# A change to a kernel

A Trainium2 kernel in Tile. Each change is traced through the code before it is run; then its result is given, and at the end why.

## The inputs

From the reference program:

~~~python
kernel_name = 'mk_decoder_preln_d2_seqx_r4_3a4373'
~~~

The reference program's inputs, by name, type and shape:

~~~text
x: float32 [16, 112, 256]
ctx_1024: float32 [16, 375, 256]
L0_attn_Wq: float32 [256, 256]
L0_attn_bq: float32 [256]
L0_attn_Wk: float32 [256, 256]
L0_attn_bk: float32 [256]
L0_attn_Wv: float32 [256, 256]
L0_attn_bv: float32 [256]
L0_attn_Wo: float32 [256, 256]
L0_attn_bo: float32 [256]
L0_xattn_W_Q: float32 [256, 256]
L0_xattn_b_Q: float32 [256]
L0_xattn_W_K: float32 [256, 256]
L0_xattn_b_K: float32 [256]
L0_xattn_W_V: float32 [256, 256]
L0_xattn_b_V: float32 [256]
L0_xattn_W_O: float32 [256, 256]
L0_xattn_b_O: float32 [256]
L0_ffn_gate_w: float32 [256, 16]
L0_ffn_gate_b: float32 [16]
L0_ffn_shared_wg: float32 [256, 128]
L0_ffn_shared_wu: float32 [256, 128]
L0_ffn_shared_wd: float32 [128, 256]
L0_ffn_experts_wg: float32 [16, 256, 128]
L0_ffn_experts_wu: float32 [16, 256, 128]
L0_ffn_experts_wd: float32 [16, 128, 256]
L1_attn_W_qkv: float32 [256, 3072]
L1_attn_W_out: float32 [1024, 256]
L1_xattn_g1: float32 [256]
L1_xattn_b1: float32 [256]
L1_xattn_g2: float32 [256]
L1_xattn_b2: float32 [256]
L1_xattn_Wq: float32 [256, 512]
L1_xattn_Wkv: float32 [256, 1024]
L1_xattn_Wout: float32 [512, 256]
L1_xattn_bout: float32 [256]
L1_ffn_router_w: float32 [256, 8]
L1_ffn_router_b: float32 [8]
L1_ffn_w_c_fc: float32 [8, 256, 1024]
L1_ffn_b_c_fc: float32 [8, 1, 1024]
L1_ffn_w_gate: float32 [8, 256, 1024]
L1_ffn_b_gate: float32 [8, 1, 1024]
L1_ffn_w_c_proj: float32 [8, 1024, 256]
L1_ffn_b_c_proj: float32 [8, 1, 256]
~~~

## The kernel

This version passes the check below. Parts that the changes do not touch are left out, as marked.

~~~python
from contextlib import ExitStack
import numpy as np
import concourse.bass as bass
import concourse.tile as tile
from concourse import mybir
from concourse._compat import with_exitstack
F32 = mybir.dt.float32
U32 = mybir.dt.uint32
AF = mybir.ActivationFunctionType
ALU = mybir.AluOpType
AX = mybir.AxisListType
PSUM = bass.MemoryType.PSUM
DRAM = bass.MemoryType.DRAM
B, L, D = 16, 112, 256
S = 375
KC = 125
NKC = S // KC
NT = B * L
E0 = 16
BLK = 128
NB0 = (2 * NT + E0 * (BLK - 1)) // BLK
NB_MEAN = 2 * NT // BLK + E0 // 2
E1, CAP, HF = 8, 33, 1024
HB = B // 2
P0 = 12
PB = CAP - P0
NA, NL = P0 * B, PB * B
RANKS = 4
EPS_LN = 1e-5
EPS_Z = 1e-6
BIG = 1e30
def _constants():
    p = np.arange(128)
    idx = (np.float32(np.pi / 2) * np.arange(1, L + 1, dtype=np.float32) / np.float32(L)).astype(np.float32)
    sin, cos = np.sin(idx), np.cos(idx)
    tok = np.zeros((128, 2), np.float32)
    tok[:L, 0], tok[:L, 1] = sin, cos
    both = 14.0 * (tok[:L].astype(np.float64) @ tok[:L].astype(np.float64).T)
    comp = np.zeros((128, L))
    comp[:L] = both
    sums = np.zeros((128, 2))
    sums[:L, 0] = both.sum(axis=0)
    sums[:L, 1] = 1 / tok[:L].astype(np.float64).sum(axis=1)
    half = np.arange(8)
    block = np.concatenate(
        [p[:, None] // 16 == np.arange(128)[None, :] // 16, p[:, None] // 16 == half[None, :]], axis=1
    )
    rows = lambda r: np.broadcast_to(np.asarray(r, np.float32)[None, :], (128, len(r)))
    parts = {
        "ident": np.eye(128),
        "tok": tok,
        "block": block,
        "comp": comp,
        "sums": sums,
        "one16": (p[:, None] % 32 == 16),
        "none_id": 2 * NT + p[:, None],
        "before": p[:, None] < np.arange(L)[None, :],
        "ones": np.ones((128, 128)),
# ... lines 59 to 65 stand in the diff
                & ((p[:, None] + 128 * i) // E0 < np.arange(B * E0)[None, :] // E0)
                for i in range(2)
            ],
            axis=1,
        ),
        "same": p[:, None] % E0 == np.arange(E0)[None, :],
        "full": rows(BLK * np.arange(NT // BLK)),
        "lower": rows((np.arange(E0)[None, :] < np.arange(E0)[:, None]).ravel()),
        "io_blk": rows(np.arange(NB0)),
        "row_id": 2 * p[:, None] + np.concatenate([2 * L * np.arange(B) + k for k in range(2)])[None, :],
    }
    at, out, o = {}, [], 0
    for name, a in parts.items():
        at[name] = (o, a.shape[1])
        out.append(np.asarray(a, np.float32))
        o += a.shape[1]
    return np.ascontiguousarray(np.concatenate(out, axis=1)), at
CONSTS, CONST_AT = _constants()
@with_exitstack
def tile_decoder(ctx: ExitStack, tc: tile.TileContext, t: dict, out: bass.AP):
    nc = tc.nc
    def pool(stack, name, bufs, **kw):
        return stack.enter_context(tc.tile_pool(name=name, bufs=bufs, **kw))
    cp = pool(ctx, "const", 1)
    xp = pool(ctx, "x", 1)
    sm = pool(ctx, "small", 3)
    wp = pool(ctx, "w", 1)
    banks = pool(ctx, "ps", 8, space=PSUM, reuse_waits="tile")
    dr = pool(ctx, "dram", 1, space=DRAM)
    def bank():
        return banks.tile([128, 512], F32, tag="B", name="pT")
    mm = nc.tensor.matmul
    def mm_sum(o, terms):
        for i, (l, r) in enumerate(terms):
            mm(o, l, r, start=(i == 0), stop=(i == len(terms) - 1))
    def bcast(ap, n):
        return ap.unsqueeze(len(ap.shape)).to_broadcast(list(ap.shape) + [n])
    def over(ap, n):
        return ap.unsqueeze(1).to_broadcast([ap.shape[0], n, ap.shape[1]])
    x = xp.tile([L, B, D], F32, tag="x", name="x_res")
    xnT = xp.tile([128, 2, NT], F32, tag="xnT", name="xnT")
    call = cp.tile([128, CONSTS.shape[1]], F32, tag="call", name="call")
    early = CONST_AT["before"][0]
    nc.scalar.dma_start(call[:, :early], t["consts"][:, :early])
# ... lines 110 to 114 left out
    def const(name, p=128):
        o, n = CONST_AT[name]
        return call[:p, o : o + n]
    ident = const("ident")
    ones = const("ones")
# ... lines 120 to 125 left out
    def load_w(at, parts):
        views, o = [], at
        for w in parts:
# ... lines 129 to 131 left out
            views.append(v)
# ... lines 133 to 184 left out
    def normed(dst, src, mv, r):
        nc.vector.tensor_scalar(dst, src, mv, r, ALU.subtract, ALU.mult)
    def rstd_pow(r, var):
        nc.gpsimd.tensor_scalar(r, var, EPS_LN, None, ALU.add)
        nc.gpsimd.tensor_tensor(r, r, power[: r.shape[0], : r.shape[1]], ALU.pow)
    def norm_one(lp, b, keep=None, affine=None, dst=None):
        if keep is None:
# ... lines 192 to 195 left out
        xn = lp.tile([L, D], F32, tag="xn", name="xn", bufs=2) if dst is None else dst
        stats_of(mv, x[:, b, :])
        rstd_pow(r, mv[:, 1:2])
        normed(xn, x[:, b, :], mv[:, 0:1], r)
        if affine is not None:
            mv2 = sm.tile([L, 2], F32, tag="nmv", name="nmv", bufs=4)
            r2 = sm.tile([L, 1], F32, tag="nr", name="nr", bufs=4)
            stats_of(mv2, xn)
            rstd_pow(r2, mv2[:, 1:2])
            normed(xn, xn, mv2[:, 0:1], r2)
        def to_xnT():
            pt = bank()
            for c in range(2):
                nc.tensor.transpose(pt[:, c * L : (c + 1) * L], xn[:, c * 128 : (c + 1) * 128], ident[:L, :L])
            if affine is None:
# ... lines 211 to 225 left out
    def top_two(lp, v, n, rev):
        nb = v.shape[1]
        bn = lambda name: lp.tile([L, nb, n], F32, tag=f"tt_{name}", name=name, bufs=1)
        b1 = lambda name: lp.tile([L, nb], F32, tag=f"tt_{name}", name=name, bufs=1)
        got = []
        cur = v
        for k in range(2):
            m, at, oh = b1(f"m{k}"), b1(f"at{k}"), bn(f"oh{k}")
            eq = bn("eq")
            nc.vector.tensor_reduce(m, cur, AX.X, ALU.max)
            nc.vector.tensor_tensor(eq, cur, bcast(m, n), ALU.is_equal)
            nc.vector.tensor_tensor(eq, eq, over(rev, nb), ALU.mult)
            nc.vector.tensor_reduce(at, eq, AX.X, ALU.max)
            nc.vector.tensor_tensor(oh, eq, bcast(at, n), ALU.is_equal)
            got.append((oh, m))
            if k == 0:
                cur = bn("rest")
                nc.vector.scalar_tensor_tensor(
# ... lines 244 to 247 left out
                    ALU.mult,
                    ALU.add,
# ... lines 250 to 272 left out
    def empty_rows():
        nc.gpsimd.memset(fill, 0.0)
        nc.gpsimd.tensor_copy(fill[:, D : D + 1], const("none_id"))
# ... lines 276 to 278 left out
    def swiglu(sp, pg, pu, n):
        sg = sp.tile([128, n], F32, tag=f"sg{n}", name="sg", bufs=3)
        nc.scalar.activation(sg, pg, AF.Silu)
        nc.vector.tensor_tensor(sg, sg, pu, ALU.mult)
        return sg
    AHEAD = (0, 4, 8, 12)
# ... lines 285 to 294 left out
    def norm_ahead(i):
        for j in range(NKC):
            n = AHEAD[i] * NKC + j
            normed(acxs[i][:, j, :], acxs[i][:, j, :], cmv[:, n, 0:1], cr[:, n : n + 1])
# ... lines 299 to 344 left out
    def take(n):
        for _ in range(n):
            ahead.pop(0)()
# ... lines 348 to 351 left out
    one16 = const("one16")
    kz, qz, va, mx = [], [], [], []
    def x0_buffers(p):
        i = len(kz)
        one = lambda shape, name: p.tile(shape, F32, tag=f"{name}{i}", name=f"{name}{i}")
        kz.append(one([128, NQ, S], "kz"))
        qz.append(one([128, NQ, L], "qz"))
        va.append(one([KC, NKC, 16, 32], "va"))
        mx.append(one([L, NQ, 4, 32], "mx"))
# ... lines 361 to 384 left out
    def prep_q(b):
# ... lines 386 to 393 left out
        for hf in range(2):
            nc.vector.tensor_scalar(
                qn[:, hf, :], pq[:, hf * L : (hf + 1) * L], vec(hf), 0.25, ALU.add, ALU.mult
# ... lines 397 to 406 left out
    def prep_v(b):
        cT = cTs.pop(b)
        for j in range(NKC):
            pv = bank()
            mm_sum(pv[:KC, :D], [(cT[:, c, j * KC : (j + 1) * KC], xwv[:, c, :]) for c in range(2)])
            nc.vector.tensor_tensor(
# ... lines 413 to 415 left out
                ALU.add,
            )
    x0_buffers(e0)
    with ExitStack() as ph:
        lp = pool(ph, "a0", 2)
# ... lines 421 to 427 left out
        tok, block = const("tok", L), const("block")
        heads = lambda a: a.rearrange("p (f h) -> p f h", f=2)
        qks, vas, v2s, qss, qfs, kvs, outs, mvs, xns = ({} for _ in range(9))
# ... lines 431 to 442 left out
        def norm0(b):
            mv, r = mvs.pop(b)
            xns[b] = lp.tile([L, D], F32, tag="xn", name="xn", bufs=3)
            normed(xns[b], x[:, b, :], mv[:, 0:1], r)
            nc.gpsimd.tensor_add(x[:, b, :], x[:, b, :], bo2[:, 0, :])
        def norm0_T(b):
            xn = xns.pop(b)
            pt = bank()
            for c in range(2):
                nc.tensor.transpose(pt[:, c * L : (c + 1) * L], xn[:, c * 128 : (c + 1) * 128], ident[:L, :L])
            nc.scalar.copy(xnT[:, :, b * L : (b + 1) * L], pt[:, : 2 * L].rearrange("p (c l) -> p c l", l=L))
        def project0(b):
# ... lines 455 to 460 left out
            nc.vector.tensor_tensor(qkf, pqk[:L, :], bqkv[:, 0:2, :].rearrange("p i d -> p (i d)"), ALU.add)
# ... lines 462 to 464 left out
            nc.vector.tensor_tensor(va, pv[:L, :D], bqkv[:, 2, :], ALU.add)
            nc.gpsimd.tensor_tensor(qk, qk, bcast(top, 16), ALU.subtract)
            nc.scalar.activation(qkf, qkf, AF.Exp)
            qks[b], vas[b] = qk, va
        def by_place(b):
# ... lines 470 to 475 left out
            nc.vector.tensor_reduce(tot, qk[:, 16:, :], AX.X, ALU.add)
            nc.vector.reciprocal(tot, tot)
            rs = sm.tile([L, 2, 16], F32, tag="a0rs", name="rs", bufs=2)
            nc.vector.tensor_tensor(rs, bcast(tok, 16), over(tot, 2), ALU.mult)
            v2 = lp.tile([L, 2, 2, 136], F32, tag="v2", name="v2")
            nc.scalar.copy(v2[:, :, :, 128:], rs.rearrange("p s (f h) -> p f s h", f=2))
            for s, e in enumerate((nc.vector, nc.gpsimd)):
                e.tensor_tensor(
                    v2[:, :, s, :128].rearrange("p f (h m) -> p f h m", m=16),
                    va.rearrange("p (f h m) -> p f h m", f=2, m=16),
                    bcast(heads(rs[:, s, :]), 16),
                    ALU.mult,
                )
            qss[b], v2s[b] = qs, v2
        def features(b):
            qs, v2, qk = qss.pop(b), v2s.pop(b), qks.pop(b)
# ... lines 492 to 500 left out
            for f in range(2):
# ... lines 502 to 509 left out
                nc.vector.tensor_tensor(
                    kv[:, f, :, :136], pk[:, :272].rearrange("p (s n) -> p s n", s=2), over(block, 2), ALU.mult
                )
            qfs[b] = qf
        def branches(b):
            qf, kv, va = qfs.pop(b), kv2[b % 2], vas.pop(b)
# ... lines 516 to 518 left out
            mm(pc[:L, :D], const("comp", L), va, start=True, stop=True)
            o3 = po[:L, :288].rearrange("p (f n) -> p f n", n=144)
            sums = const("sums", L)
# ... lines 522 to 524 left out
            zt = o3[:, :, 128:136]
            nc.vector.tensor_scalar(sq, o3[:, :, 136:], sums[:, 1:2], None, ALU.mult)
            nc.vector.scalar_tensor_tensor(zs[0], sq, EPS_Z, zt, ALU.mult, ALU.max)
            nc.vector.scalar_tensor_tensor(zs[1], sq, sums[:, 0:1], zt, ALU.mult, ALU.add)
            nc.vector.reciprocal(z, z)
# ... lines 530 to 533 left out
            nc.vector.tensor_tensor(
                a[:, 0, :].rearrange("p (f h m) -> p f h m", f=2, m=16),
                o3[:, :, :128].rearrange("p f (h m) -> p f h m", m=16),
                bcast(heads(sh[:, 0, :]), 16),
                ALU.mult,
            )
            nc.vector.tensor_tensor(
                a[:, 1, :].rearrange("p (h m) -> p h m", m=16),
                pc[:L, :D].rearrange("p (h m) -> p h m", m=16),
                bcast(sh[:, 1, :], 16),
                ALU.mult,
# ... lines 545 to 547 left out
        def out_T0(b):
            a = outs.pop(b)
# ... lines 550 to 594 left out
    with ExitStack() as ph:
        lp = pool(ph, "x0", 2)
# ... lines 597 to 609 left out
        mvs, xns = {}, {}
# ... lines 611 to 616 left out
        def norm(b, dst=None):
            mv, r = mvs.pop(b)
            xn = lp.tile([L, D], F32, tag="xn", name="xn", bufs=2) if dst is None else dst
            normed(xn, x[:, b, :], mv[:, 0:1], r)
            xns[b] = xn
        def norm_T(b):
            xn = xns.pop(b)
            pt = bank()
            for c in range(2):
                nc.tensor.transpose(pt[:, c * L : (c + 1) * L], xn[:, c * 128 : (c + 1) * 128], ident[:L, :L])
# ... lines 627 to 630 left out
        def scores(b, g):
            ps = [bank() for _ in range(4)]
# ... lines 633 to 639 left out
        def shifted(b, g):
# ... lines 641 to 643 left out
            nc.vector.tensor_tensor(qm, pm[:, :L], qz[b % 2][:, g, :], ALU.add)
            return qm
        def weights(b, g, qm):
            pw = [bank() for _ in range(4)]
# ... lines 648 to 658 left out
            for i in range(4):
                nc.scalar.activation(pr[:, i, :], pw[i][:KC, : NKC * L], AF.Exp)
# ... lines 661 to 676 left out
        def divide(b):
            oq = oqs.pop(b)
# ... lines 679 to 683 left out
            nc.vector.reciprocal(rd, p3[:, :, 16])
            o = lp.tile([L, D], F32, tag="o", name="o")
            nc.vector.tensor_tensor(
                o.rearrange("p (h d) -> p h d", d=16), p3[:, :, :16], bcast(rd, 16), ALU.mult
            )
            os_[b] = o
        def out_T(b):
            o = os_.pop(b)
# ... lines 692 to 701 left out
        def logits(b):
            pl = bank()
            mm_sum(pl[:L, :E0], [(xT(c, b), gate_w[:, c, :]) for c in range(2)])
            nc.vector.tensor_tensor(lg[:, b, :], pl[:L, :E0], gate_b, ALU.add)
# ... lines 706 to 715 left out
        with tc.manual_schedule(engines={E.PE, E.DVE, E.Pool, E.SP}):
# ... lines 717 to 737 left out
            for n, (b, g) in enumerate(quads):
# ... lines 739 to 753 left out
                if b:
# ... lines 755 to 760 left out
                    if g == 3:
                        out_proj(b - 1, oT.pop(b - 1))
# ... lines 763 to 781 left out
                if behind is not None:
# ... lines 783 to 801 left out
    with ExitStack() as ph:
        lp = pool(ph, "f0", 2)
# ... lines 804 to 826 left out
        kap.append(pool(ph, "ahead", 2))
        with tc.manual_schedule(engines={mybir.EngineType.PE, mybir.EngineType.DVE}):
            lgf = lg.rearrange("p b n -> p (b n)")
            nc.scalar.activation(lgf, lgf, AF.Exp, scale=-1.0)
            nc.vector.tensor_scalar(lgf, lgf, 1.0, None, ALU.add)
            nc.vector.reciprocal(lgf, lgf)
            (oh0, v0), (oh1, v1) = top_two(l1, lg, E0, const("rev16", L))
            flat = lambda a: a.rearrange("p b n -> p (b n)")
            both = one([L, B * E0], "both")
            nc.vector.tensor_add(both, flat(oh0), flat(oh1))
# ... lines 837 to 847 left out
            later = const("later").rearrange("p (i n) -> p i n", i=2)
            mm_sum(
                pr[:L, : B * E0],
                [(const("before", L), both)] + [(cnt[:, i, :], later[:, i, :]) for i in range(2)],
            )
            pn = bank()
            mm_sum(pn[:L, :E0], [(cnt[:, i, :], const("same")) for i in range(2)])
            tot = one([L, B], "tot")
            meta = one([L, 2, B, 2], "meta")
            nc.vector.tensor_add(tot, v0, v1)
            nc.vector.reciprocal(tot, tot)
            nc.vector.tensor_copy(meta[:, :, :, 0], const("row_id", L).rearrange("p (k b) -> p k b", k=2))
            for k, v in enumerate((v0, v1)):
# ... lines 861 to 865 left out
            nc.vector.tensor_tensor(
                nt, over(const("full", L), E0), bcast(pn[:L, :E0], NT // BLK), ALU.is_lt
            )
            nb, sb, end = one([L, E0], "nb"), one([L, E0], "sb"), one([L, E0], "end")
            nc.vector.tensor_reduce(nb, nt, AX.X, ALU.add)
            lo = one([L, E0, E0], "lo")
            nc.vector.tensor_tensor(
                lo, const("lower", L).rearrange("p (e f) -> p e f", f=E0), over(nb, E0), ALU.mult
            )
            nc.vector.tensor_reduce(sb, lo, AX.X, ALU.add)
            pos = one([L, B, E0], "pos")
            nc.vector.scalar_tensor_tensor(
                pos, over(sb, B), float(BLK), pr[:L, : B * E0].rearrange("p (b n) -> p b n", n=E0), ALU.mult, ALU.add
            )
            slots = []
            for k, o in enumerate((oh0, oh1)):
                at, su = one([L, B], f"at{k}"), l1.tile([L, B], U32, tag=f"su{k}", name=f"su{k}")
                nc.vector.tensor_tensor(o, o, pos, ALU.mult)
                nc.vector.tensor_reduce(at, o, AX.X, ALU.add)
                nc.vector.tensor_copy(su, at)
                slots.append(su)
            nc.vector.tensor_add(end, sb, nb)
            eb = l1.tile([1, NB0, E0], F32, tag="eb", name="eb")
            nc.vector.tensor_tensor(
                eb, over(end[:1], NB0), bcast(const("io_blk", 1), E0), ALU.is_le
            )
            ebs = l1.tile([1, NB0], F32, tag="ebs", name="ebs")
            nc.vector.tensor_reduce(ebs, eb, AX.X, ALU.add)
            nc.vector.tensor_scalar(ebs, ebs, float(E0 - 1), 768.0, ALU.min, ALU.mult)
# ... lines 895 to 898 left out
            def scatter(group, dst, at, src):
# ... lines 900 to 905 left out
                tc.declare_no_dep(i, group=group, reason="rows of their own")
                tc.add_to_no_dep_group(group, i)
                names[group].append(i.name)
            def after_all(group, i):
                for n in names[group]:
                    tc.add_manual_dep(
                        i.ins, n, mybir.DependencyInfo(mybir.DependencyClass.Sync, mybir.DependencyReason.DATA), reason="rows"
                    )
            def rows_to(k, g):
                for b in range(4 * g, 4 * g + 4):
                    scatter("xg", xg, slots[k][:, b : b + 1], xrow[:, b, :])
# ... lines 917 to 925 left out
        with tc.manual_schedule(engines={mybir.EngineType.PE, mybir.EngineType.DVE}):
            xbs, xTs, cols, acts, aTs = {}, {}, {}, {}, {}
            def fetch(j):
                if j < stop:
# ... lines 930 to 933 left out
                    if j in (12, 17, 22):
                        with tc.issue_after(got.ins):
                            w_qkv.extend(load_w(2 * WR + 2048 * i, [t["L1_attn_W_qkv"][i]]))
# ... lines 937 to 942 left out
            def up(j):
                cols[j] = nc.tensor.value_load(ebi[0:1, j : j + 1], min_val=0, max_val=(E0 - 1) * 768)
                xt = xTs.pop(j)
# ... lines 946 to 951 left out
            def turn_act(j):
                pt = bank()
                nc.tensor.transpose(pt[:, :BLK], acts.pop(j), ident)
                aTs[j] = lp.tile([128, BLK], F32, tag="aT", name="aT", bufs=3)
                nc.scalar.copy(aTs[j], pt[:, :BLK])
            def down(j):
                xb = xbs.pop(j)
                po = bank()
                mm(po[:, :D], aTs.pop(j), ew[:, bass.ds(cols.pop(j) + 512, D)], start=True, stop=True)
                os_ = lp.tile([BLK, D], F32, tag="os", name="os", bufs=8)
                nc.scalar.activation(os_, po[:, :D], AF.Copy, scale=xb[:, D + 1 : D + 2])
                to = lp.tile([BLK, 1], U32, tag="to", name="to", bufs=8)
                own = lp.tile([BLK, 1], F32, tag="own", name="own", bufs=8)
                nc.vector.tensor_scalar(own, xb[:, D : D + 1], 2.0 * NT - 0.5, float(j * BLK), ALU.is_gt, ALU.mult)
                nc.vector.tensor_tensor(to, own, xb[:, D : D + 1], ALU.add)
                scatter("yo", yo, to[:, 0:1], os_[:, :])
# ... lines 968 to 990 left out
    rp = pool(ctx, "route", 1)
    cxp = pool(cstack, "cx", 2)
    ffn1_units = []
    for a in range(RANKS):
        ffn1_units += [(0, 2 * a), (0, 2 * a + 1), (1, a)]
    ffn1_more = [(1, r) for r in range(RANKS, E1)]
    FFN1_W = [t["L1_ffn_w_c_fc"], t["L1_ffn_w_gate"], t["L1_ffn_w_c_proj"]]
    def load_ffn1(n, ks=(0, 1, 2)):
        units = ffn1_units + ffn1_more
        if n >= len(units):
            return
        by_rank, e = units[n]
        o = (n + 1) % 2 * WR
        if 0 in ks:
            w_ffn1[n] = []
            if by_rank:
                ids[e] = nc.sync.value_load(rank_ids[0][0:1, e : e + 1], min_val=0, max_val=E1 - 1)
        for k in ks:
            w = FFN1_W[k]
            c, m = w.shape[1] // 128, w.shape[2]
            at = o + k * 2 * HF
            v = w_all[:, at : at + c * m].rearrange("p (c n) -> p c n", c=c)
            if by_rank:
                nc.sync.dma_start(v, w[bass.ds(ids[e], 1)].rearrange("e (c p) n -> p (e c) n", p=128))
            else:
                nc.sync.dma_start(v, rows_of(w[e]))
            w_ffn1[n].append(v)
    w_ffn1, ids, rank_ids = {}, {}, []
    mv1 = cp.tile([L, B, 2], F32, tag="mv1", name="mv1")
    r1 = cp.tile([L, B], F32, tag="r1", name="r1")
    lg1 = cp.tile([L, B, E1], F32, tag="lg1", name="lg1")
    prob = [cp.tile([L, B], F32, tag=f"prob{k}", name=f"prob{k}") for k in range(2)]
    place = [cp.tile([L, B], F32, tag=f"place{k}", name=f"place{k}") for k in range(2)]
    pos1 = [rp.tile([L, B], F32, tag=f"pos1{k}", name=f"pos1{k}") for k in range(2)]
    exp1 = [rp.tile([L, B], F32, tag=f"exp1{k}", name=f"exp1{k}") for k in range(2)]
    need = rp.tile([L, E1], F32, tag="need", name="need")
    nc.gpsimd.memset(need, 0.0)
    first_in = rp.tile([128, 2, E1, P0, B], F32, tag="first_in", name="first_in")
    more_in = w_all[:, 2 * WR : 2 * WR + 2 * E1 * NL]
    more_at = more_in.rearrange("p (c e s b) -> p c e s b", c=2, e=E1, b=B)
    def logits1(b):
        pl = bank()
        mm_sum(pl[:L, :E1], [(xT(c, b), router_w[:, c, :]) for c in range(2)])
        nc.vector.tensor_tensor(lg1[:, b, :], pl[:L, :E1], router_b, ALU.add)
# ... lines 1035 to 1046 stand in the diff
            before = const("before", L)
            mm_sum(pc[:L, : 4 * E1], [(before, oh[0])])
# ... lines 1049 to 1057 stand in the diff
                    tmp, o3, pc[:L, 4 * k * E1 : 4 * (k + 1) * E1].rearrange("p (b n) -> p b n", n=E1), ALU.mult
                )
                nc.vector.tensor_reduce(pos, tmp, AX.X, ALU.add)
# ... lines 1061 to 1075 stand in the diff
        dm, xn = made
        for c in range(2):
            pe = bank()
            mm(pe[:, : E1 * CAP], xn[:, c * 128 : (c + 1) * 128], dm, start=True, stop=True)
            src = pe[:, : E1 * CAP].rearrange("p (e s) -> p e s", s=CAP)
# ... lines 1081 to 1094 stand in the diff
        lp = pool(ph, "a1", 2)
        w_q, w_k, w_v = w_qkv
        bout = lp.tile([L, D], F32, tag="bout", name="bout", bufs=1)
        nc.gpsimd.dma_start(bout, t["L1_xattn_bout"].partition_broadcast(L))
        rows = lambda k: slice(64 * k, 64 * k + 64)
        late = []
        def evac(n, dst, src):
            if n % 2:
                nc.scalar.copy(dst, src)
            else:
                nc.vector.tensor_copy(dst, src)
        def project(oT, w, n_c, b, **ln):
            po = bank()
            mm_sum(po[:L, :D], [(oT[:, c, :], w[:, c, :]) for c in range(n_c)])
            nc.vector.tensor_add(x[:, b, :], x[:, b, :], po[:L, :D])
            late.append(norm_one(lp, b, **ln))
        qk1, v1 = {}, {}
        def pieces1(g):
            p, u = g // 2, g % 2
            def qk_piece(i, m0):
                if (i, m0) == (0, 0):
                    qk1[g] = lp.tile([128, 2, 4, 2 * L], F32, tag="qk", name="qk")
                w = w_q if i == 0 else w_k
                pq = bank()
                for m in range(2):
                    c0 = (4 * u + m0 + m) * 128
                    mm_sum(
                        pq[:, m * 2 * L : (m + 1) * 2 * L],
                        [(w[:, c, c0 : c0 + 128], xT(c, 2 * p, 2)) for c in range(2)],
                    )
                src = pq[:, : 4 * L].rearrange("p (m l) -> p m l", m=2)
                dst = qk1[g][:, i, m0 : m0 + 2, :]
                if i == 0:
                    nc.scalar.mul(dst, src, 0.125)
                else:
                    nc.vector.tensor_copy(dst, src)
            def v_piece(i):
                if i == 0:
                    v1[g] = lp.tile([L, 2, 512], F32, tag="v", name="v")
                pv = bank()
                mm_sum(pv[:L, :], [(xT(c, 2 * p + i), w_v[:, c, u * 512 : (u + 1) * 512]) for c in range(2)])
                evac(1, v1[g][:, i, :], pv[:L, :])
            return [lambda i=i, m0=m0: qk_piece(i, m0) for m0 in (0, 2) for i in range(2)] + [
                lambda i=i: v_piece(i) for i in range(2)
            ]
        def scores1(g, i):
            ps = [bank() for _ in range(2)]
            for s in range(4):
                for k in range(2):
                    q, kk = (qk1[g][rows(k), j, s, i * L : (i + 1) * L] for j in range(2))
# ... lines 1145 to 1147 left out
            for k in range(2):
                p3 = ps[k][:L, : 4 * L].rearrange("p (s n) -> p s n", n=L)
                nc.vector.tensor_reduce(top[:, k, :], p3, AX.X, ALU.max, negate=True)
                nc.vector.tensor_tensor(pr[:, k], p3, bcast(top[:, k, :], L), ALU.add)
            prf = pr.rearrange("p k s n -> p (k s n)")
            nc.scalar.activation(prf, prf, AF.Exp)
            den = sm.tile([L, 2, 4], F32, tag="den1", name="den", bufs=2)
            nc.vector.tensor_reduce(den, pr, AX.X, ALU.add)
            nc.vector.reciprocal(den, den)
            for k in range(2):
                nc.gpsimd.tensor_tensor(pr[:, k], pr[:, k], bcast(den[:, k, :], L), ALU.mult)
# ... lines 1159 to 1168 left out
        def values1(g, i, pT):
# ... lines 1170 to 1173 left out
            for s in range(4):
                for k in range(2):
                    h = 2 * s + k
                    mm(
                        po[rows(k), s * L : (s + 1) * L],
                        v1[g][:, i, h * 64 : (h + 1) * 64],
# ... lines 1180 to 1197 left out
        def c_piece(b, c):
            if c == 0:
                fetch(own.index(b) + 2)
                for j in range(NKC):
                    n = b * NKC + j
                    normed(cxs[b][:, j, :], cxs[b][:, j, :], cmv[:, n, 0:1], cr[:, n : n + 1])
# ... lines 1204 to 1228 left out
        def scores(b, u):
            ps = [bank() for _ in range(4)]
            for s in range(2):
                for k in range(2):
                    m = 2 * u + s
                    mm(
                        ps[2 * s + k][:L, :S],
                        qTs[b // 2][rows(k), m, (b % 2) * L : (b % 2 + 1) * L],
                        kTs[b][rows(k), m, :],
# ... lines 1238 to 1243 left out
            for i in range(4):
                nc.vector.tensor_reduce(top[:, i : i + 1], ps[i][:L, :S], AX.X, ALU.max, negate=True)
                nc.scalar.activation(
                    pr[:, i, :],
                    ps[i][:L, :S],
                    AF.Exp,
# ... lines 1250 to 1253 left out
                if i % 2:
                    nc.vector.reciprocal(den[:, i - 1 : i + 1], den[:, i - 1 : i + 1])
                    for n in (i - 1, i):
                        nc.gpsimd.tensor_scalar(pr[:, n, :], pr[:, n, :], den[:, n : n + 1], None, ALU.mult)
# ... lines 1258 to 1270 left out
        def values(b, u, pT):
# ... lines 1272 to 1274 left out
            for s in range(2):
                for j in range(NKC):
                    for k in range(2):
                        h = 4 * u + 2 * s + k
                        mm(
                            po[rows(k), s * L : (s + 1) * L],
# ... lines 1281 to 1291 left out
        def flush(n):
            while len(late) > n:
                late.pop(0)()
# ... lines 1295 to 1306 left out
        with tc.manual_schedule(engines={mybir.EngineType.PE}):
            for b in range(4):
                got = combine(b)
                late.append(norm_one(lp, b))
            with tc.issue_after(got):
                w_o, wkv, wq, wo = load_w(
                    0, [t[f"L1_{n}"] for n in ("attn_W_out", "xattn_Wkv", "xattn_Wq", "xattn_Wout")]
                )
                load_ffn1(0)
            flush(2)
            todo = [f for g in range(G) for f in pieces1(g)]
            do(todo[:9])
            todo = todo[9:] + x1_first
            flush(0)
            pr = scores1(0, 0)
            units = [(g, i) for g in range(G) for i in range(2)]
            for n, (g, i) in enumerate(units):
                nxt = scores1(*units[n + 1]) if n + 1 < len(units) else None
                k = 3 if n < 29 or n == 30 else 1
                if n == 0:
                    do(todo[:k])
                pT = turned1(pr)
                if n < 31:
                    flush(0)
                if n % 2 == 0 and n // 2 + 4 < B:
                    got = combine(n // 2 + 4)
                    late.append(norm_one(lp, n // 2 + 4))
                if n and units[n - 1][0] % 2:
                    b = 2 * (units[n - 1][0] // 2) + units[n - 1][1]
                    project(oT1.pop(b), w_o, 8, b, affine=(4, 6))
                if n == 25:
                    with tc.issue_after(got):
                        fetch(0)
                        fetch(1)
                if n == 30:
                    k_load(0)
                    v_load(0)
                if n:
                    do(todo[:k])
                todo = todo[k:]
                values1(g, i, pT)
                pr = nxt
            do(todo)
            pr = scores(0, 0)
            project(oT1.pop(B - 1), w_o, 8, B - 1, affine=(4, 6))
            after = []
            def routed(b):
# ... lines 1354 to 1363 stand in the diff
                pr = scores(*units[n + 1]) if n + 1 < len(units) else None
                if u == 0:
                    nc.gpsimd.tensor_add(x[:, b, :], x[:, b, :], bout)
                made = b + 1 < B and b + 1 not in AHEAD
                if made and u == 0 and b:
                    c_piece(b + 1, 0)
                    c_piece(b + 1, 1)
# ... lines 1371 to 1378 stand in the diff
                        after.append(lambda b=b - 1: routed(b))
                if u == 0 and b:
                    project(oT2.pop(b - 1), wo, 4, b - 1, keep=(mv1, r1))
                if b % 2 and b + 1 < B:
                    q_piece((b + 1) // 2, 2 * u)
                    q_piece((b + 1) // 2, 2 * u + 1)
                if made:
                    if u == 0:
                        k_piece(b + 1, 0)
                        k_piece(b + 1, 1)
                        v_piece(b + 1, 0)
                    else:
                        v_piece(b + 1, 1)
                        v_piece(b + 1, 2)
                        k_piece(b + 1, 2)
                        k_piece(b + 1, 3)
                values(b, u, pT)
        project(oT2.pop(B - 1), wo, 4, B - 1, keep=(mv1, r1), dst=xn15)
        load_ffn1(1)
        after.append(lambda: routed(B - 1))
        while len(after) > 1:
            after.pop(0)()
    cstack.close()
    with ExitStack() as ph:
        lp = pool(ph, "f1", 2)
        l1 = pool(ph, "f1one", 1)
        one = lambda shape, name: l1.tile(shape, F32, tag=name, name=name)
        NJ = HF // 128
        KA, KL = E1 * P0, RANKS * PB
        oT_first = xnT.rearrange("p c n -> p (c n)")[:, : 2 * B * KA].rearrange("p (c b s) -> p c b s", c=2, b=B)
        oT_more = one([128, 2, B, KL], "oT_more")
        units = ffn1_units + ffn1_more
        cols, hTs = {}, {}
        def ranks():
            pn = bank()
            mm(pn[:, :E1], ones[:L, :], need, start=True, stop=True)
            key, rank, ids_f = one([128, E1], "key"), one([128, E1], "rank"), one([128, E1], "ids_f")
            sq = lambda name: one([128, E1, E1], name)
            cmp, at_rank = sq("cmp"), sq("at_rank")
            io8 = const("io8")
            nc.vector.scalar_tensor_tensor(key, pn[:, :E1], float(E1), const("rev8"), ALU.mult, ALU.add)
            nc.vector.tensor_tensor(cmp, over(key, E1), bcast(key, E1), ALU.is_gt)
            nc.vector.tensor_reduce(rank, cmp, AX.X, ALU.add)
            nc.vector.tensor_tensor(at_rank, over(rank, E1), bcast(io8, E1), ALU.is_equal)
            nc.vector.tensor_tensor(cmp, at_rank, over(io8, E1), ALU.mult)
            nc.vector.tensor_reduce(ids_f, cmp, AX.X, ALU.add)
            u = lambda name, w: l1.tile([1, w], U32, tag=name, name=name)
            ids_u, cols_u, n_u = u("ids_u", E1), u("cols_u", E1), u("n_u", 1)
            nc.vector.tensor_copy(ids_u, ids_f[:1])
            nc.vector.tensor_scalar(cols_u, ids_f[:1], float(NL), None, ALU.mult)
            rank_ids.extend((ids_u, cols_u, n_u))
            has = one([1, E1], "has")
            nc.vector.tensor_scalar(has, key[:1], E1 + 0.5, None, ALU.is_gt)
            n_f = one([1, 1], "n_f")
            nc.vector.tensor_reduce(n_f, has, AX.X, ALU.add)
            nc.vector.tensor_copy(n_u, n_f)
            return rank, at_rank
        v_r = one([128, E1, 2 * NJ + 2], "v_r")
        def bias_of(r):
            def part(o, n, at):
                def f():
                    w = l1.tile([128, NJ, E1], F32, tag="vw", name="vw")
                    src = vT[:, at : at + E1 * n].rearrange("p (e j) -> p j e", j=n)
                    nc.vector.tensor_tensor(w[:, :n, :], src, over(ranked[1][:, r, :], n), ALU.mult)
                    nc.vector.tensor_reduce(v_r[:, r, o : o + n], w[:, :n, :], AX.X, ALU.add)
                return f
            return [part(0, NJ, 12), part(NJ, NJ, n_v), part(2 * NJ, 2, v_o)]
        idx = [one([L, B], f"idx{k}") for k in range(2)]
        def first_idx(k):
            lt = one([L, B], "lt")
            nc.vector.scalar_tensor_tensor(idx[k], exp1[k], float(P0), pos1[k], ALU.mult, ALU.add)
            nc.vector.tensor_scalar(lt, pos1[k], P0 - 0.5, None, ALU.is_lt)
            nc.vector.scalar_tensor_tensor(idx[k], idx[k], 1.0, lt, ALU.add, ALU.mult)
        def more_idx(k, group):
            lt, rk, w = one([L, B], "lt"), one([L, B], "rk"), one([L, B, E1], "rkw")
            nc.vector.tensor_tensor(w, over(const("io8", L), B), bcast(exp1[k], E1), ALU.is_equal)
            nc.vector.tensor_tensor(w, w, over(ranked[0][:L], B), ALU.mult)
            nc.vector.tensor_reduce(rk, w, AX.X, ALU.add)
            nc.vector.scalar_tensor_tensor(idx[k], rk, float(PB), pos1[k], ALU.mult, ALU.add)
            nc.vector.tensor_scalar(lt, pos1[k], P0 - 0.5, None, ALU.is_gt)
            nc.vector.scalar_tensor_tensor(idx[k], idx[k], float(P0 - 1 + group * KL), lt, ALU.subtract, ALU.mult)
        def share_jobs(to, width, made):
            slots = const("slots", L)[:, 1 : width + 1]
            at = {}
            def shares(g, k):
                w = lp.tile([L, 4, KA], F32, tag=f"share{k}", name=f"share{k}")
                at[g, k] = w[:, :, :width]
                bs = slice(4 * g, 4 * g + 4)
                nc.vector.tensor_tensor(at[g, k], over(slots, 4), bcast(idx[k][:, bs], width), ALU.is_equal)
                nc.vector.tensor_tensor(at[g, k], at[g, k], bcast(prob[k][:, bs], width), ALU.mult)
            def both(g):
                nc.vector.tensor_add(at[g, 0], at[g, 0], at[g, 1])
            def turned(g):
# ... lines 1472 to 1474 left out
                nc.scalar.copy(to[:width, 4 * g : 4 * g + 4, :].rearrange("p b l -> p (b l)"), pt[:width, : 4 * L])
            jobs = [lambda k=k: made(k) for k in range(2)]
            for g in range(B // 4):
                jobs += [lambda g=g: shares(g, 0), lambda g=g: shares(g, 1), lambda g=g: both(g)]
                jobs.append(lambda g=g: turned(g))
            return jobs
        def hidden(n, j):
            by_rank, e = units[n]
            wf, wg, _ = w_ffn1[n]
# ... lines 1484 to 1498 left out
            ps = [bank() for _ in range(2)]
# ... lines 1500 to 1504 left out
            nc.vector.scalar_tensor_tensor(hT[:, j, :N], ps[0][:, :N], bias[0], gt[:, :N], ALU.add, ALU.mult)
# ... lines 1506 to 1508 left out
        def outputs(n):
            by_rank, e = units[n]
            wo, hT = w_ffn1[n][2], hTs.pop(n)
            N = NL if by_rank else NA
            for m in range(2):
                po = bank()
                mm_sum(po[:, :N], [(wo[:, j, m * 128 : (m + 1) * 128], hT[:, j, :N]) for j in range(NJ)])
                if by_rank:
                    dst = oT_more[:, m, :, e % RANKS * PB : (e % RANKS + 1) * PB]
                    bias = v_r[:, e, 2 * NJ + m : 2 * NJ + m + 1]
                else:
                    dst, bias = oT_first[:, m, :, e * P0 : (e + 1) * P0], vec(v_o + 2 * e + m)
                nc.scalar.activation(
                    dst, po[:, :N].rearrange("p (s b) -> p b s", b=B), AF.Identity, bias=bias, scale=1.0
                )
        got = {}
        def turn_rows(oT, width, g):
            pt = bank()
            for i in range(2):
                for m in range(2):
                    o = (2 * i + m) * 128
                    nc.tensor.transpose(pt[:width, o : o + 128], oT[:, m, 2 * g + i, :], ident)
            got[g] = lp.tile([KA, 2, D], F32, tag="rows", name="rows", bufs=4)
            (nc.scalar.copy if g % 2 else nc.vector.tensor_copy)(
                got[g][:width].rearrange("p i d -> p (i d)"), pt[:width, : 2 * D]
            )
        def add_rows(share_T, width, g):
            rows = got.pop(g)
            po = bank()
            for i in range(2):
                mm(po[:L, i * D : (i + 1) * D], share_T[:width, 2 * g + i, :], rows[:width, i, :], start=True, stop=True)
            xb = x[:, 2 * g : 2 * g + 2, :].rearrange("p b d -> p (b d)")
            nc.vector.tensor_add(xb, xb, po[:L, :])
        def store(g):
            for i, e in enumerate((nc.sync, nc.scalar)):
                e.dma_start(out[2 * g + i], x[:, 2 * g + i, :])
        share_first, share_more = one([KA, B, L], "share_first"), one([KA, B, L], "share_more")
        G2 = B // 2
        def all_rows(oT, share_T, width, last=None):
            for g in range(G2 + 2):
                if g < G2:
                    turn_rows(oT, width, g)
                if g > 1:
                    add_rows(share_T, width, g - 2)
                    if last:
# ... lines 1554 to 1568 stand in the diff
            jobs += share_jobs(share_more, KL, lambda k: more_idx(k, 0))
            for n in range(len(ffn1_units) + 1):
                last = n == len(ffn1_units)
                if n:
                    load_ffn1(n + 1, (0, 1)) if n + 1 < len(ffn1_units) else None
                for j in range(1 if last else NJ):
                    if not last:
                        hidden(n, j)
                    if j == 0 and n:
                        outputs(n - 1)
                        load_ffn1(n + 1, (2,)) if n + 1 < len(ffn1_units) else None
                    if jobs:
                        jobs.pop(0)()
                    if n == len(ffn1_units) - 1 and j > 1:
                        for g in ((j - 2,) if j < 6 else (2 * j - 8, 2 * j - 7)):
                            turn_rows(oT_first, KA, g)
                            if g > 1:
                                add_rows(share_first, KA, g - 2)
            for g in range(G2 - 2, G2):
                add_rows(share_first, KA, g)
            all_rows(oT_more, share_more, KL, store)
        n_ranks = nc.values_load(rank_ids[2][0:1, 0:1], min_val=0, max_val=E1)
        with tc.If(n_ranks > RANKS):
            with tc.manual_schedule(engines={mybir.EngineType.DVE, mybir.EngineType.PE}):
                for r in range(RANKS, E1):
                    for f in bias_of(r):
                        f()
                for f in share_jobs(share_more, KL, lambda k: more_idx(k, 1)):
                    f()
                for i in range(len(ffn1_more)):
                    n = len(ffn1_units) + i
                    load_ffn1(n)
                    for j in range(NJ):
                        hidden(n, j)
                    outputs(n)
                all_rows(oT_more, share_more, KL, store)
_OUTS = [((B, L, D), "float32")]
def kernel(**inputs):
    import concourse.bacc as _bacc
    from concourse.bass_utils import run_bass_kernel_spmd as _run
    laid = {k: np.asarray(v) for k, v in inputs.items()}
    laid["L1_attn_W_qkv"] = laid["L1_attn_W_qkv"].reshape(D, 1024, 3).transpose(2, 0, 1)
    laid["consts"] = CONSTS
    nc = _bacc.Bacc("TRN2", target_bir_lowering=False, num_devices=1)
    arrays, args = {}, {}
    for name, a in laid.items():
        a = np.ascontiguousarray(a)
        arrays[f"in_{name}_dram"] = a
        args[name] = nc.dram_tensor(f"in_{name}_dram", a.shape, mybir.dt.from_np(a.dtype), kind="ExternalInput").ap()
    outs = [
        nc.dram_tensor(f"out_{i}_dram", shape, mybir.dt.from_np(np.dtype(dtype)), kind="ExternalOutput").ap()
# ... lines 1620 to 1625 left out
~~~

## The check

Each version is built for the chip and then run in the instruction-level simulator with its race detector on. The run must end, and the outputs must be finite and agree with the reference within bounds. A version can fail by a data race, a semaphore race, a deadlock, NaN or inf, wrong values, a read of memory that it has not written, or a refusal by the build. The simulator fills memory that was never written with NaN and refuses most reads of bytes that still belong to an earlier tile. Tile gives a tile its slot at its first write; tiles of one tag take their slots in the order in which the code first writes them, while other ready work may be reordered; a deadlock over slots is found when the kernel is built.

## Change 1, to the kernel above

~~~diff
--- before.py
+++ after.py
@@ -59,7 +59,7 @@
         "rev16": rows(E0 - np.arange(E0)),
         "rev8": rows(E1 - np.arange(E1)),
         "io8": rows(np.arange(E1)),
-        "slots": rows(np.arange(E1 * CAP)),
+        "slots": rows(np.arange(E1 * CAP + 1)),
         "later": np.concatenate(
             [
                 ((p[:, None] + 128 * i) % E0 == np.arange(B * E0)[None, :] % E0)
@@ -1035,12 +1035,6 @@
     def route1(lp, q):
         bs = slice(4 * q, 4 * q + 4)
         (oh0, v0), (oh1, v1) = top_two(lp, lg1[:, bs, :], E1, const("rev8", L))
-        p0, ex = prob[0][:, bs], prob[1][:, bs]
-        nc.vector.tensor_sub(ex, v1, v0)
-        nc.scalar.activation(ex, ex, AF.Exp)
-        nc.vector.tensor_scalar(p0, ex, 1.0, None, ALU.add)
-        nc.vector.reciprocal(p0, p0)
-        nc.vector.tensor_mul(ex, ex, p0)
         oh = [o.rearrange("p b n -> p (b n)") for o in (oh0, oh1)]
         def places():
             pc = bank()
@@ -1049,9 +1043,8 @@
             mm_sum(pc[:L, 4 * E1 : 8 * E1], [(before, oh[1]), (ones[:L, :L], oh[0])])
             b1 = lambda name: lp.tile([L, 4], F32, tag=f"rt_{name}", name=name, bufs=1)
             tmp = lp.tile([L, 4, E1], F32, tag="rt_tmp", name="tmp", bufs=1)
-            sums = lp.tile([L, E1], F32, tag="rt_sums", name="sums", bufs=1)
             for k in range(2):
-                pos, ok, more = b1(f"pos{k}"), b1(f"ok{k}"), b1(f"more{k}")
+                pos, ok = b1(f"pos{k}"), b1(f"ok{k}")
                 o3 = (oh0, oh1)[k]
                 kept, ei = pos1[k][:, bs], exp1[k][:, bs]
                 nc.vector.tensor_tensor(
@@ -1061,15 +1054,27 @@
                 nc.vector.tensor_tensor(tmp, o3, over(const("io8", L), 4), ALU.mult)
                 nc.vector.tensor_reduce(ei, tmp, AX.X, ALU.add)
                 nc.vector.tensor_scalar(ok, pos, CAP - 0.5, None, ALU.is_lt)
-                nc.vector.tensor_scalar(kept, pos, float(CAP - 1), None, ALU.min)
-                nc.vector.scalar_tensor_tensor(pos, ei, float(CAP), kept, ALU.mult, ALU.add)
-                nc.vector.scalar_tensor_tensor(pos, pos, 1.0, ok, ALU.add, ALU.mult)
-                nc.vector.tensor_scalar(place[k][:, bs], pos, -1.0, None, ALU.add)
-                nc.vector.tensor_scalar(more, kept, P0 - 0.5, None, ALU.is_gt)
-                nc.vector.tensor_tensor(tmp, o3, bcast(more, E1), ALU.mult)
+                to = place[k][:, bs]
+                nc.vector.scalar_tensor_tensor(to, ei, float(CAP), pos, ALU.mult, ALU.add)
+                nc.vector.scalar_tensor_tensor(to, to, 1.0, ok, ALU.add, ALU.mult)
+                nc.gpsimd.tensor_scalar(kept, pos, float(CAP - 1), None, ALU.min)
+        def counts():
+            p0, ex = prob[0][:, bs], prob[1][:, bs]
+            nc.vector.tensor_sub(ex, v1, v0)
+            nc.scalar.activation(ex, ex, AF.Exp)
+            nc.vector.tensor_scalar(p0, ex, 1.0, None, ALU.add)
+            nc.vector.reciprocal(p0, p0)
+            nc.vector.tensor_mul(ex, ex, p0)
+            b1 = lambda name: lp.tile([L, 4], F32, tag=f"rt_{name}", name=name, bufs=1)
+            tmp = lp.tile([L, 4, E1], F32, tag="rt_tmp", name="tmp", bufs=1)
+            sums = lp.tile([L, E1], F32, tag="rt_sums", name="sums", bufs=1)
+            for k in range(2):
+                more = b1(f"more{k}")
+                nc.vector.tensor_scalar(more, pos1[k][:, bs], P0 - 0.5, None, ALU.is_gt)
+                nc.vector.tensor_tensor(tmp, (oh0, oh1)[k], bcast(more, E1), ALU.mult)
                 nc.vector.tensor_reduce(sums, tmp.rearrange("p b n -> p n b"), AX.X, ALU.add)
                 nc.vector.tensor_add(need, need, sums)
-        return places
+        return places, counts
     def dispatch1(lp, b, made=None):
         if made is None:
             return dispatch1(lp, b, slot_rows(lp, b))
@@ -1081,14 +1086,15 @@
             copy = nc.scalar.copy if c else nc.vector.tensor_copy
             copy(first_in[:, c, :, :, b], src[:, :, :P0])
             copy(more_at[:, c, :, :, b], src[:, :, P0:])
-    def slot_rows(lp, b):
-        slots = const("slots", L)
+    def slot_rows(lp, b, xn=None):
+        slots = const("slots", L)[:, 1:]
         dm = lp.tile([L, E1 * CAP], F32, tag="dm", name="dm", bufs=2)
         d1 = lp.tile([L, E1 * CAP], F32, tag="d1", name="d1", bufs=1)
         nc.vector.tensor_scalar(d1, slots, place[0][:, b : b + 1], None, ALU.is_equal)
         nc.vector.scalar_tensor_tensor(dm, slots, place[1][:, b : b + 1], d1, ALU.is_equal, ALU.add)
-        xn = lp.tile([L, D], F32, tag="xn", name="xn", bufs=2)
-        normed(xn, x[:, b, :], mv1[:, b, 0:1], r1[:, b : b + 1])
+        if xn is None:
+            xn = lp.tile([L, D], F32, tag="xn", name="xn", bufs=2)
+            normed(xn, x[:, b, :], mv1[:, b, 0:1], r1[:, b : b + 1])
         return dm, xn
     xn15 = w_all[:L, 3 * WR - D :]
     with ExitStack() as ph:
@@ -1354,10 +1360,11 @@
                 logits1(b)
                 if b % 4 == 3:
                     q = b // 4
-                    places = route1(rp, q)
+                    places, counts = route1(rp, q)
                     after.append(places)
                     if q < B // 4 - 1:
                         after.extend(lambda b=b: dispatch1(lp, b) for b in range(4 * q, 4 * q + 4))
+                    after.append(counts)
             units = [(b, u) for b in range(B) for u in range(2)]
             for n, (b, u) in enumerate(units):
                 pT = turned(pr)
@@ -1371,8 +1378,9 @@
                 if b + 1 in AHEAD and u == 0:
                     k_load(b + 1)
                     v_load(b + 1)
-                if after:
-                    after.pop(0)()
+                for _ in range(2 if len(after) > 2 else 1):
+                    if after:
+                        after.pop(0)()
                 if late and n:
                     flush(0)
                     if b:
@@ -1554,15 +1562,24 @@
                         last(g - 2)
         with tc.manual_schedule(engines={mybir.EngineType.DVE, mybir.EngineType.PE}):
             late.pop(0)()
-            while after:
+            xns = {}
+            for b in range(B - 4, B - 1):
+                xns[b] = lp.tile([L, D], F32, tag="xn", name="xn", bufs=3)
+                nc.gpsimd.tensor_scalar(
+                    xns[b], x[:, b, :], mv1[:, b, 0:1], r1[:, b : b + 1], ALU.subtract, ALU.mult
+                )
+            xns[B - 1] = xn15
+            after.pop(0)()
+            while len(after) > 1:
                 after.pop(0)()
-            made = {b: slot_rows(lp, b) for b in (B - 4, B - 3)}
-            ranked = ranks()
+            made = {b: slot_rows(lp, b, xns[b]) for b in (B - 4, B - 3)}
             for b in range(B - 4, B):
                 dispatch1(lp, b, made.pop(b))
                 if b + 2 < B:
-                    made[b + 2] = slot_rows(lp, b + 2)
-            jobs = bias_of(0)
+                    made[b + 2] = slot_rows(lp, b + 2, xns[b + 2])
+            ranked = []
+            jobs = [after.pop(0), lambda: ranked.extend(ranks())]
+            jobs += bias_of(0)
             jobs += share_jobs(share_first, KA, first_idx)
             for r in range(1, RANKS):
                 jobs += bias_of(r)
~~~

### Trace

Step 1. Hunks in order.
- "slots" widens from 264 to 265 columns; later constants shift by one column through CONST_AT.
- route1 loses the prob block (prob[0], prob[1], Exp).
- places loses sums, more and the need update.
- place becomes one-based, and kept moves to nc.gpsimd. A new counts closure takes prob and need over (tags rt_tmp, rt_sums, rt_more).
- slot_rows uses slots[:, 1:] and an optional xn.
- routed appends counts after the dispatches.
- The a1 loop pops up to two jobs per unit.
- f1 makes three xn tiles on gpsimd (bufs=3), uses xn15 for batch 15, and turns counts and ranks into the first two jobs.

Step 2. Slot values. Does one-based placing match? `const("slots", L)[:, 1:]` gives 1..264, width E1*CAP = 264, the shape of dm. With ei=7, pos=32, `to` = 231+32 = 263, then (263+1)*1 = 264, the last column. With pos=33, ok=0 and `to`=0, which matches no column. With e=0, pos=0 the value is 1, column 0. Formerly place was one less and slots started at 0, so dm is equal. Dropping the clamp before place is harmless because ok zeroes that product. share_jobs slices `[:, 1 : width + 1]` with width 96 or 84 and still gets 1..width. Call and the DMA take their widths from CONSTS, so no offset is stale.

Step 3. Operands of kept. `nc.gpsimd.tensor_scalar(kept, pos, float(CAP - 1), None, ALU.min)` reads pos, a tensor_reduce result in an SBUF tile of rp, and writes pos1 in SBUF. pc, the PSUM operand, stays on DVE. The Trainium skill bars GpSimd from PSUM, and every operand here is in SBUF. Reader and writer are on different engines, and these are tile accesses, so waits are generated. The next places rewrites rt_pos0 with bufs=1 only after the Pool read; that read depends on earlier DVE work alone, so no cycle arises.

Step 4. Lifetimes of oh0, oh1, v0, v1. They come from top_two with bufs=1, and counts now reads them much later. Could route1(q+1) rewrite tt_oh0 before counts(q)? The queue by hand, with rN for routed(N): project(b-1) runs at unit (b,0), so flush at (b,1) appends r(b-1), after that unit's pops.
- (4,1): append r3. (5,0): length 1, one pop, r3 runs; queue = places, d0, d1, d2, d3, counts.
- (5,1): length 6, pops places and d0; append r4.
- (6,0): length 5, pops d1, d2; queue d3, counts, r4.
- (6,1): length 3, pops d3, counts; append r5.
- (7,0): length 2, pops r4. (7,1): pops r5, append r6. (8,0): pops r6. (8,1): append r7. (9,0): r7.
The pattern repeats every four batches. counts(0) is emitted at (6,1), and the next top_two at (9,0). The last cycle has r11 at (13,0), counts(2) at (14,1), r12 at (15,0), r13 at (15,1), with r14 appended there. Order holds.

Step 5. End of the queue. After the loop r15 is appended: [r14, r15]. `while len(after) > 1` runs r14. In f1, late runs first, giving xnT for batch 15, and `after.pop(0)()` runs r15, leaving [places, counts], as q=3 adds no dispatches. The while runs places and stops at [counts]. `jobs = [after.pop(0), ...]` takes exactly counts. The list is neither short nor long.

Step 6. Two dispatches per unit against tag "xn" of a1, bufs=2. A late norm_one holds an xn until its transposes at flush, and PE order is fixed. Could a dispatch need the slot of a pending xn whose transposes lie behind it on PE? At (5,1) A4 from project(4) is pending and only d0 allocates, in the other slot; then flush. At (6,0) d1 and d2 allocate with nothing pending, before project(5). At (6,1) A5 is pending and only d3 allocates, since the second pop is counts. In rotation: A4 slot 0, d0 slot 1, d1 slot 0, d2 slot 1, A5 slot 0, d3 slot 1. Each earlier user's PE readers are emitted before the reuse, so even strict rotation produces no cycle. dm (2) and d1 (1) are consumed inside each dispatch.

Step 7. x[12..14], mv1 and r1 were completed by the project calls at (13,0), (14,0) and (15,0). The Pool op has fp32 SBUF data and two [L,1] fp32 scalars, with the same subtract-then-mult as normed. Three tiles with bufs=3 are allocated before any is read, so none blocks. dm is requested for 12 and 13, then for 14 after dispatch 12, then for 15 after dispatch 13: two suffice. Growth is 1 KiB per partition plus 4 bytes; the total cannot be formed, as pool lines are left out.

Step 8. xn15. Does it still hold the normalised row at dispatch 15? `project(..., keep=(mv1, r1), dst=xn15)` makes norm_one write xn15; affine is None, so no second normalisation follows in it. It lies at w_all[3*WR-256 : 3*WR]. WR's definition is left out, but w_qkv places three 2048-column parts from 2*WR and a unit spans 6144, pointing to WR=6144. more_in ends at 2*WR + 2*8*336 = 2*WR+5376, below 2*WR+5888. load_ffn1 writes only the first two WR regions. Nothing printed overwrites it before `dispatch1(lp, 15, ...)`. The bout add to x[15] precedes project, so xn15 equals the fresh normalisation it replaces.

Step 9. Deferred ranks. Who reads ranked or rank_ids first? jobs: counts, ranks, three bias_of(0) parts, first_idx twice, shares(0,0): exactly the eight pops of n=0. ranked starts as [] and is extended in place with (rank, at_rank) before bias_of(0) reads ranked[1]. load_ffn1(2) at n=1 is the first by-rank unit and finds rank_ids filled. Unit 2's bias v_r[:,0] is written in n=0. Middle: bias_of(1) ends at job 26, in n=3, needed at n=5. Last: 2+3+18+9+18 = 50 jobs end in n=6, before share_first is used at n=11; 97 pops exist. prob is complete before shares(0,0). ranks reads need after the fourth counts, both ordered by tile dependencies.

Step 10. PE and DVE program order in f1: hidden(0,0), then counts on DVE and ACT, hidden(0,1), then the ranks matmul waiting on need. Every wait points to an earlier instruction, and pn is one of eight banks drained by DVE at once. No cycle was found.

Step 11. Weighing. Values match, queue order puts each counts before the next top_two, and no slot cycle appears. The riskiest access is the read of xn15 at dispatch 15, closed by `dst=xn15` and the end of more_in. Remaining risk is the unprinted space total and the left-out body of hidden. The forecast is a pass.

Verdict before the run: it passes the check (chance of passing: 88 in 100).

### Result

The version passed the check. It also gave the right result on a Trainium2 chip.

## Why change 1 passed

A near version read memory that it had not written, or went out of bounds:

~~~text
RuntimeError: Attempt to read data for sbuf tensor place0_8820 (id: 1053) accessed memory that's uninitialized
~~~

From that version to this one:

~~~diff
--- before.py
+++ after.py
@@ -1570,4 +1570,5 @@
                 )
             xns[B - 1] = xn15
+            after.pop(0)()
             while len(after) > 1:
                 after.pop(0)()
~~~

After the a1 loop, `while len(after) > 1` leaves exactly one entry: `routed(B - 1)`. This entry calls `logits1(15)`, then `route1(rp, 3)`, and appends `places` and `counts`, but no dispatches, because `q < B // 4 - 1` fails. `places` for q=3 is the sole writer of `place[k][:, 12:16]`, which `slot_rows` reads for batches 12 to 15.

In f1 the added `after.pop(0)()` runs that single entry unconditionally. The list becomes [places, counts], the `while` runs `places`, and `jobs = [after.pop(0), ...]` receives `counts`.

In the near version a list of length one fails `len(after) > 1` at once. `jobs` then receives `routed(B - 1)` in place of `counts`, and the `places` that this job appends later is never called, so `slot_rows(lp, 12, ...)` reads columns of `place[0]` that nobody wrote. The message reports uninitialized memory in `place0_8820`, which is `place[0]`. The first reader is likely the `tensor_scalar` of `slot_rows` for batch 12; the message does not print the instruction. The rule comes from the check: a version can fail by a read of memory that it has not written.

The new Pool write of `kept` uses only SBUF operands, and `dst=xn15` supplies the row for batch 15, so this order also gives right values. The reported chip run agrees; the near version on a chip is not run.

The trace in hindsight. Step 5 decided it: it counted the queue as [r15], then [places, counts], then [counts], and so covered the line that the near version lacks, although step 11 ranked the `xn15` read as riskier. Step 8 inferred WR = 6144 from a left-out definition, and step 7 could not form the space total; the build settles that the space fits, and the matching outputs support the `xn15` read. The hidden body in step 10 stayed unprinted; the run ended without deadlock.

To carry over. When a change makes a queued job append further jobs and drains the queue with `while len(after) > 1`, count the entries at every drain and check that the job writing each later-read tile really runs.
